# A change to a kernel

A Trainium2 kernel in Tile for eight cores. Each change is traced through the code before it is run; then its result is given, and at the end why.

## The inputs

From the reference program:

~~~python
kernel_name = 'mk_prb_d1_jaxref_r4_21e582'
~~~

The reference program's inputs, by name, type and shape, before any split over the cores:

~~~text
L0_attn_x: bfloat16 [4, 1024, 256]
L0_attn_Wq: bfloat16 [256, 256]
L0_attn_bq: bfloat16 [256]
L0_attn_Wk: bfloat16 [256, 256]
L0_attn_bk: bfloat16 [256]
L0_attn_Wv: bfloat16 [256, 256]
L0_attn_bv: bfloat16 [256]
L0_attn_Wo: bfloat16 [256, 256]
L0_attn_bo: bfloat16 [256]
L0_ffn_Wr: bfloat16 [256, 8]
L0_ffn_W1: bfloat16 [8, 256, 1024]
L0_ffn_b1: bfloat16 [8, 1024]
L0_ffn_W2: bfloat16 [8, 1024, 256]
L0_ffn_b2: bfloat16 [8, 256]
~~~

## The kernel

This version passes the check below. Parts that the changes do not touch are left out, as marked.

~~~python
import numpy as np
import ml_dtypes
from contextlib import ExitStack
from concourse import mybir
import concourse.bass as bass
F32 = mybir.dt.float32
BF = mybir.dt.bfloat16
I32 = mybir.dt.int32
U32 = mybir.dt.uint32
ACT = mybir.ActivationFunctionType
ALU = mybir.AluOpType
AX = mybir.AxisListType
ET = mybir.EngineType
GROUPS = [list(range(8))]
ALL8 = ("core_a", "core_b", "hbm")
GELU_AT = 40
BOUND = (70.0 * 16.0) ** 2
def input_shard_spec():
    return {
        "L0_ffn_W1": (ALL8, None, None),
        "L0_ffn_b1": (ALL8, None),
        "L0_ffn_W2": (ALL8, None, None),
        "L0_ffn_b2": (ALL8, None),
    }
def _constants():
    b = ml_dtypes.bfloat16
    p = np.arange(128)
    ident = np.eye(128)
    upper = (p[:, None] < p[None, :]).astype(np.float32)
    iota = np.broadcast_to(p[None, :], (128, 128))
    perm = np.zeros((2, 128, 128))
# ... lines 32 to 39 left out
    cb = np.concatenate([ident, upper, iota, perm[0], perm[1], blk, col, row], axis=1)
    cf = np.zeros((128, 96), np.float32)
# ... lines 42 to 60 left out
    rope = np.tile(rope, (8, 1, 1))
    return cb.astype(b), cf, rope.astype(b)
def kernel(tc, ins, outs):
    nc = tc.nc
    V, S, P, T, D = nc.vector, nc.scalar, nc.gpsimd, nc.tensor, nc.sync
    x_all = ins["L0_attn_x"][:, :, :].flatten_outer_dims()
# ... lines 67 to 72 left out
    NOSYNC = mybir.DependencyInfo(mybir.DependencyClass.NoSync, mybir.DependencyReason.DATA)
    with ExitStack() as es:
        sb = es.enter_context(tc.sbuf_pool(name="sb", bufs=1))
        wk = es.enter_context(tc.sbuf_pool(name="wk", bufs=3))
        nmp = es.enter_context(tc.sbuf_pool(name="nm", bufs=1))
        pp = es.enter_context(tc.sbuf_pool(name="pp", bufs=8))
        dr = es.enter_context(tc.tile_pool(name="dr", bufs=1, space=bass.MemoryType.DRAM))
        psS = es.enter_context(tc.psum_pool(name="psS", bufs=2))
        psA = es.enter_context(tc.psum_pool(name="psA", bufs=1))
        psM = es.enter_context(tc.psum_pool(name="psM", bufs=2))
        psC = es.enter_context(tc.psum_pool(name="psC", bufs=1))
        x8 = sb.tile([128, 8, 256], BF, name="x8")
        cb = sb.tile([128, 768], BF, name="cb")
        ident, upper, iota = cb[:, 0:128], cb[:, 128:256], cb[:, 256:384]
        perm = [cb[:, 384:512], cb[:, 512:640]]
        blk = cb[:, 640:672]
        wr = sb.tile([128, 2, 8], BF, name="wr")
        W = {nm: sb.tile([128, 2, 256], BF, name="w_" + nm) for nm in ("Wq", "Wk", "Wv")}
        WS = {nm: sb.tile([128, 2, 256], BF, name="ws_" + nm) for nm in ("Wq", "Wk")}
        brow = sb.tile([3, 256], BF, name="brow")
        brs = sb.tile([3, 256], BF, name="brs")
        rope = sb.tile([128, 2, 1024], BF, name="rope")
        cf = sb.tile([128, 96], F32, name="cf")
        bos = sb.tile([1, 2, 256], BF, name="bos")
        wo = sb.tile([128, 2, 256], BF, name="wo")
        w1 = sb.tile([128, 2, 1024], BF, name="w1")
        w2 = sb.tile([128, 8, 256], BF, name="w2")
        b1h = sb.tile([128, 8], BF, name="b1h")
        mhalf = sb.tile([128, 4], F32, name="mhalf")
        ones = sb.tile([128, 128], BF, name="ones")
        mv = sb.tile([128, 8, 2], F32, name="mv")
        rstd = sb.tile([128, 8], F32, name="rstd")
        nmr = sb.tile([128, 8], F32, name="nmr")
        xn = sb.tile([128, 8, 256], BF, name="xn")
        xnT = sb.tile([128, 2, 1024], BF, name="xnT")
        xT = sb.tile([128, 2, 512], BF, name="xT")
        warm = sb.tile([128, 2], F32, name="warm")
        bc = sb.tile([128, 2, 6], F32, name="bc")
        bvs = sb.tile([128, 2], BF, name="bvs")
        a2a_i = sb.tile([128, 8, 12], F32, name="a2a_i")
        a2a_o = sb.tile([128, 8, 12], F32, name="a2a_o")
        pay = sb.tile([128, 32, 7], BF, name="pay")
        one64 = sb.tile([128, 64], F32, name="one64")
        vv = sb.tile([128, 8, 16, 32], BF, name="vv")
        dense = dr.tile([4096, 256], BF, name="dense")
        z = sb.tile([128, 2048], BF, name="z")
        mxc = sb.tile([128, 2], F32, name="mxc")
        def wload(eng, tile, nm):
            eng.dma_start(out=tile[:], in_=ins[nm][:, :].rearrange("(c p) n -> p c n", p=128))
        def swap_pairs(copy, dst, src):
            a = src.rearrange("p (n two) -> p n two", two=2)
            o = dst.rearrange("p (n two) -> p n two", two=2)
            for i in range(2):
                copy(o[:, :, i], a[:, :, 1 - i])
        def flat(t):
            return t[:].rearrange("p c n -> p (c n)")
        def bn(t):
            st = wk.tile([128, 6], F32, name="st")
            V.bn_stats(st[:], x8[:, t, :])
            return st
        def aggr(t, st):
            V.bn_aggr(mv[:, t, :], st[:])
        def inv_std(hh):
            ve = wk.tile([128, 4], F32, name="ve")
            sl = slice(4 * hh, 4 * hh + 4)
            V.tensor_scalar(ve[:], mv[:, sl, 1], 1e-5, None, op0=ALU.add)
            P.tensor_tensor(rstd[:, sl], ve[:], mhalf[:], op=ALU.pow)
        def stats(hh):
            ts = range(4 * hh, 4 * hh + 4)
            prev = None
            for t in ts:
                st = bn(t)
                if prev is not None:
                    aggr(t - 1, prev)
                prev = st
            aggr(4 * hh + 3, prev)
            inv_std(hh)
        def neg_mean(hh, eng):
            sl = slice(4 * hh, 4 * hh + 4)
            if eng is V:
                V.scalar_tensor_tensor(nmr[:, sl], in0=mv[:, sl, 0], scalar=-1.0, in1=rstd[:, sl], op0=ALU.mult, op1=ALU.mult)
            else:
                P.tensor_tensor(nmr[:, sl], mv[:, sl, 0], rstd[:, sl], op=ALU.mult)
                P.tensor_scalar(nmr[:, sl], nmr[:, sl], -1.0, None, op0=ALU.mult)
        def xnorm(t, eng):
            eng.tensor_scalar(xn[:, t, :], x8[:, t, :], rstd[:, t:t + 1], nmr[:, t:t + 1], op0=ALU.mult, op1=ALU.add)
        def transposes(pool, tag, src, t0, copies):
            pt = pool.tile([128, 2, 512], BF, name=tag)
            for t in range(4):
                for c in range(2):
                    T.transpose(pt[:, c, 128 * t:128 * t + 128], src[:, t0 + t, 128 * c:128 * c + 128], ident)
            for c, copy in enumerate(copies):
                copy(c, pt)
        order = es.enter_context(ExitStack())
        order.enter_context(tc.manual_schedule(engines={ET.DVE, ET.Pool, ET.Activation, ET.SP}))
        if True:
# ... lines 169 to 172 left out
            wload(S, W["Wk"], "L0_attn_Wk")
            for i, nm in enumerate(("bq", "bk", "bv")):
                D.dma_start(out=brow[i:i + 1, :], in_=ins["L0_attn_" + nm][:].rearrange("(o n) -> o n", o=1))
            V.memset(warm[:], 0.0)
            P.memset(mhalf[:], -0.5)
            P.memset(ones[:], 1.0)
            P.memset(mxc[:], 0.0)
            P.memset(one64[:], 1.0)
            S.activation(warm[:, 0:1], warm[:, 1:2], ACT.Exp)
            D.dma_start(out=rope[:], in_=rope_d[:, :, bass.ds(half * 512, 1024)])
            D.dma_start(out=cf[:], in_=cf_d[:, :])
            D.dma_start(out=x8[:, 4:8, :], in_=x_all[bass.ds((pid // 2) * 1024 + (1 - half) * 512, 512), :].rearrange("(t p) d -> p t d", p=128))
            wload(D, W["Wv"], "L0_attn_Wv")
            D.dma_start(out=b1h[:], in_=ins["L0_ffn_b1"][0, :].rearrange("(p c) -> p c", p=128))
            D.dma_start(out=bos[:, 0, :], in_=ins["L0_attn_bo"][:].rearrange("(o n) -> o n", o=1))
            D.dma_start(out=bos[:, 1, :], in_=ins["L0_ffn_b2"][:, :])
            wload(D, wo, "L0_attn_Wo")
            D.dma_start(out=w1[:], in_=ins["L0_ffn_W1"][0, :, :].rearrange("(c p) n -> p c n", p=128))
            D.dma_start(out=w2[:], in_=ins["L0_ffn_W2"][0, :, :].rearrange("(p c) n -> p c n", p=128))
# ... lines 192 to 195 left out
            lg = psC.tile([128, 5, 8], F32, name="c")
# ... lines 197 to 201 left out
            bps = psM.tile([128, 2, 6], F32, name="m")
# ... lines 203 to 207 left out
            csum = wk.tile([128, 1, 8], F32, name="csum")
            lo = sb.tile([128, 4, 8], F32, name="lo")
            mx = wk.tile([128, 4], F32, name="mx")
            sm = wk.tile([128, 4], F32, name="sm")
            rc = wk.tile([128, 4], F32, name="rc")
            ex = sb.tile([128, 4, 8], F32, name="ex")
# ... lines 214 to 232 left out
            transposes(psS, "s", xn, 0, [lambda c, pt: S.copy(xnT[:, 0, 0:512], pt[:, 0, :]), lambda c, pt: V.tensor_copy(xnT[:, 1, 0:512], pt[:, 1, :])])
            with tc.collective(replica_groups=GROUPS, shared_outs=[a2a_o[:]], sems=1) as cc:
                (r,) = cc.sems
                inc = cc.remote_dma_broadcast_einops(a2a_o[:], a2a_i[:], remote_sem=r, rearrange="R p S f -> S p R f")
                cc.wait_inc(r, inc, acquire=[a2a_o[:]])
            stats(1)
            neg_mean(1, P)
            for t in range(4, 8):
                xnorm(t, P)
            P.memset(vv[:, :, :, 16:32], 1.0)
            P.memset(z[:], 0.0)
            for i in range(4):
                D.dma_start(out=dense[:].rearrange("(p q) d -> p (q d)", p=128)[:, i * 2048:(i + 1) * 2048], in_=z[:])
        NS = [4, 2, 4, 2]
        kg = [sb.tile([128, 1024], BF, name="kg%d" % g) for g in range(4)]
        qs = [sb.tile([128, NS[g], 512], BF, name="qs%d" % g) for g in range(4)]
        qf = [sb.tile([128, 512], BF, name="qf%d" % t) for t in range(2)]
        kf = [sb.tile([128, 1024], BF, name="kf%d" % t) for t in range(2)]
        tt = {}
        def proj(nm, t, sl, pool, act=False):
            n = sl.stop - sl.start
            if pool is psS:
                pab = psS.tile([128, 2, 512], F32, name="s")
                pa, pb = pab[:, 0, 0:n], pab[:, 1, 0:n]
            elif n == 256:
                pab = psM.tile([128, 2, 256], F32, name="m")
                pa, pb = pab[:, 0, :], pab[:, 1, :]
            else:
                pa = psM.tile([128, 512], F32, name="m")[:]
                pb = psM.tile([128, 512], F32, name="m")[:]
            for wt, ps in ((W["W" + nm], pa), (WS["W" + nm], pb)):
                for c in range(2):
                    T.matmul(ps, lhsT=wt[:, c, 128 * t:128 * t + 128], rhs=xnT[:, c, sl], start=(c == 0), stop=(c == 1))
            t1 = wk.tile([128, 512], BF, name="t1")[:, 0:n]
            t2 = wk.tile([128, 512], BF, name="t2")[:, 0:n]
            i = "qkv".index(nm)
            tt[nm] = (t1, t2)
            for k, (ps, to) in enumerate(((pa, t1), (pb, t2))):
                bias = bc[:, t, 3 * k + i:3 * k + i + 1]
                if act:
                    S.activation(to, ps, ACT.Identity, bias=bias)
                    V.tensor_tensor(to, to, rope[:, k, sl], op=ALU.mult)
                else:
                    V.scalar_tensor_tensor(to, in0=ps, scalar=bias, in1=rope[:, k, sl], op0=ALU.add, op1=ALU.mult)
                yield
        def kproj(t, hh, pool, eng, act=False):
            sl = slice(512 * hh, 512 * hh + 512)
            yield from proj("k", t, sl, pool, act)
            t1, t2 = tt["k"]
            eng.tensor_tensor(kf[t][:, sl], t1, t2, op=ALU.add)
            if eng is V:
                yield
            for a in range(2):
                eng.tensor_scalar(kg[2 * t + a][:, sl], kf[t][:, sl], cf[:, a:a + 1], cf[:, 2 + a:3 + a], op0=ALU.mult, op1=ALU.add)
                if eng is V:
                    yield
        def qproj(t, qb, pool):
            sl = slice(256 * qb, 256 * qb + 256)
            yield from proj("q", t, sl, pool)
            t1, t2 = tt["q"]
            V.tensor_tensor(qf[t][:, sl], t1, t2, op=ALU.add)
            yield
            n = 0
            for a in range(2):
                g = 2 * t + a
                for s in range(NS[g]):
                    c = (8 + 4 * a + s) if NS[g] == 4 else (4 + 2 * a + s)
                    V.tensor_scalar(qs[g][:, s, sl], qf[t][:, sl], cf[:, c:c + 1], None, op0=ALU.mult)
                    n += 1
                    if n % 2 == 0:
                        yield
        def vproj(k2):
            ps = psM.tile([128, 2, 256], F32, name="m")
            for i in range(2):
                for c in range(2):
                    T.matmul(ps[:, i, :], lhsT=xnT[:, c, 128 * (2 * k2 + i):128 * (2 * k2 + i) + 128], rhs=W["Wv"][:, c, :], start=(c == 0), stop=(c == 1))
            V.tensor_copy(vv[:, 2 * k2:2 * k2 + 2, :, 0:16], ps[:].rearrange("p k (h i) -> p k h i", h=16))
            yield
        def other_half():
            transposes(psM, "m", xn, 4, [lambda c, pt: S.copy(xnT[:, :, 512:1024], pt[:])])
            return iter(())
        def chain(*makers):
            for m in makers:
                yield from m()
        filler = chain(
            lambda: vproj(0), lambda: vproj(1), lambda: kproj(0, 1, psM, P), lambda: vproj(2), lambda: vproj(3),
            lambda: qproj(1, 0, psM), lambda: kproj(1, 0, psM, P), lambda: kproj(1, 1, psM, P),
            lambda: qproj(0, 1, psM), lambda: qproj(1, 1, psM))
        def fill(n=1):
            for _ in range(n):
                next(filler, None)
        def run(g):
            for _ in g:
                pass
        run(kproj(0, 0, psS, V, act=True))
        run(qproj(0, 0, psS))
        other_half()
        sc = sb.tile([128, 8, 4], F32, name="sc")
        V.tensor_copy(sc[:], a2a_o[:, :, 0:4])
        scv = sc[:].rearrange("p r t -> p (r t)")
        hi_i = sb.tile([128, 32], I32, name="hi_i")
        lo_i = sb.tile([128, 32], I32, name="lo_i")
        V.tensor_single_scalar(hi_i[:], scv.bitcast(I32), 15, op=ALU.logical_shift_right)
        V.tensor_single_scalar(lo_i[:], scv.bitcast(I32), 32767, op=ALU.bitwise_and)
        key1 = sb.tile([128, 32], F32, name="key1")
        V.tensor_copy(key1[:], hi_i[:])
        key2 = sb.tile([128, 32], F32, name="key2")
        V.tensor_copy(key2[:], lo_i[:])
        b732 = [128, 7, 32]
        def search(key, name):
            thr = sb.tile([128, 1], F32, name=name)
            V.memset(thr[:], 0.0)
            for k in range(5):
                st = cf[:, 16 + 7 * k:23 + 7 * k]
                ge = wk.tile(b732, BF, name="ge")
                V.scalar_tensor_tensor(ge[:], in0=key[:].unsqueeze(1).to_broadcast(b732), scalar=thr[:], in1=st.unsqueeze(2).to_broadcast(b732), op0=ALU.subtract, op1=ALU.is_ge)
                cnt = wk.tile([128, 7], BF, name="cnt")
                with nc.allow_low_precision("counts up to 32 are exact in bf16"):
                    V.tensor_reduce(cnt[:], ge[:], axis=AX.X, op=ALU.add)
                tot = psC.tile([128, 7], F32, name="c")
                T.matmul(tot[:], lhsT=ones[:], rhs=cnt[:], start=True, stop=True)
                fill()
                junk = wk.tile([128, 7], F32, name="junk")
                n = wk.tile([128, 1], F32, name="n")
                V.tensor_scalar(junk[:], tot[:], 1023.5, None, op0=ALU.is_ge, op1=ALU.add, accum_out=n[:])
                V.scalar_tensor_tensor(thr[:], in0=n[:], scalar=float(2 ** (12 - 3 * k)), in1=thr[:], op0=ALU.mult, op1=ALU.add)
            return thr
        h_t = search(key1, "h_t")
        dlt = sb.tile([128, 32], F32, name="dlt")
        V.tensor_scalar(dlt[:], key1[:], h_t[:], 1.0, op0=ALU.subtract, op1=ALU.min)
        V.tensor_scalar(dlt[:], dlt[:], -1.0, 32768.0, op0=ALU.max, op1=ALU.mult)
        V.tensor_tensor(key2[:], key2[:], dlt[:], op=ALU.add)
        l_t = search(key2, "l_t")
        ind = sb.tile([128, 2, 32], BF, name="ind")
        V.tensor_scalar(ind[:, 0, :], key2[:], l_t[:], None, op0=ALU.is_gt)
        V.tensor_scalar(ind[:, 1, :], key2[:], l_t[:], None, op0=ALU.is_equal)
        indf = ind[:].rearrange("p a c -> p (a c)")
        pf = psC.tile([128, 2, 64], F32, name="c")
        T.matmul(pf[:, 0, :], lhsT=upper, rhs=indf, start=True, stop=True)
        T.matmul(pf[:, 1, :], lhsT=ones[:], rhs=indf, start=True, stop=True)
        cs = sb.tile([128, 64], F32, name="cs")
        fill()
        V.tensor_tensor_scan(cs[:], one64[:], pf[:, 1, :], initial=0.0, op0=ALU.mult, op1=ALU.add)
        V.tensor_tensor(cs[:], cs[:], pf[:, 1, :], op=ALU.subtract)
        V.tensor_tensor(cs[:], cs[:], pf[:, 0, :], op=ALU.add)
        V.scalar_tensor_tensor(cs[:], in0=cs[:], scalar=-4096.0, in1=indf, op0=ALU.add, op1=ALU.mult)
        posi = sb.tile([128, 32], I32, name="posi")
        V.scalar_tensor_tensor(posi[:], in0=cs[:, 0:32], scalar=4096.0, in1=cs[:, 32:64], op0=ALU.add, op1=ALU.add)
        pl_i = sb.tile([128, 2, 32], I32, name="pl_i")
        V.tensor_single_scalar(pl_i[:, 0, :], posi[:], 127, op=ALU.bitwise_and)
        V.tensor_single_scalar(pl_i[:, 1, :], posi[:], 7, op=ALU.logical_shift_right)
        fill()
        plf = sb.tile([128, 2, 32], BF, name="plf")
        V.tensor_copy(plf[:], pl_i[:])
        pay3 = pay[:].rearrange("p (r t) k -> p r t k", r=8)
        P.tensor_copy(pay[:, :, 0], cb[:, 704:736])
        P.tensor_copy(pay[:, :, 1], cb[:, 672:704])
        P.tensor_copy(pay3[:, :, :, 2], a2a_o[:, :, 0:4])
        for k in range(2):
            src = a2a_o[:, :, 4 + 4 * k:8 + 4 * k]
            P.tensor_copy(pay3[:, :, :, 3 + 2 * k], src)
            P.tensor_tensor(pay3[:, :, :, 4 + 2 * k], src, pay3[:, :, :, 3 + 2 * k], op=ALU.subtract)
        ohh = sb.tile([128, 32, 8], BF, name="ohh")
        V.tensor_tensor(ohh[:], plf[:, 1, :].unsqueeze(2).to_broadcast([128, 32, 8]), iota[:, 0:8].unsqueeze(1).to_broadcast([128, 32, 8]), op=ALU.is_equal)
        rhs = sb.tile([128, 32, 7, 8], BF, name="rhs")
        idp = psC.tile([128, 56], F32, name="c")
        for q in range(4):
            cs8 = slice(8 * q, 8 * q + 8)
            b88 = [128, 8, 7, 8]
            V.tensor_tensor(rhs[:, cs8], pay[:, cs8].unsqueeze(3).to_broadcast(b88), ohh[:, cs8].unsqueeze(2).to_broadcast(b88), op=ALU.mult)
            oh = wk.tile([128, 8, 128], BF, name="oh")
            b8 = [128, 8, 128]
            V.tensor_tensor(oh[:], plf[:, 0, cs8].unsqueeze(2).to_broadcast(b8), iota.unsqueeze(1).to_broadcast(b8), op=ALU.is_equal)
            for i in range(8):
                c = 8 * q + i
                T.matmul(idp[:], lhsT=oh[:, i, :], rhs=rhs[:, c, :, :].rearrange("p k h -> p (k h)"), start=(c == 0), stop=(c == 31))
        ids = sb.tile([128, 7, 8], F32, name="ids")
        V.tensor_copy(ids[:], idp[:].rearrange("p (k h) -> p k h", k=7))
        tok = sb.tile([128, 8], U32, name="tok")
        V.scalar_tensor_tensor(tok[:], in0=ids[:, 1, :], scalar=128.0, in1=ids[:, 0, :], op0=ALU.mult, op1=ALU.add)
        gat = ids[:, 2, :]
        rn = sb.tile([128, 2, 8], F32, name="rn")
        V.tensor_tensor(rn[:], ids[:, 3:7:2, :], ids[:, 4:7:2, :], op=ALU.add)
        run(filler)
        P.tensor_copy(bvs[:], bc[:, :, 2])
        nk = psM.tile([128, 512], F32, name="m")
        nq = psM.tile([64, 512], F32, name="m")
        for t in range(2):
            for hh in range(2):
                sq = wk.tile([128, 512], BF, name="sq")
                P.tensor_tensor(sq[:], kf[t][:, 512 * hh:512 * hh + 512], kf[t][:, 512 * hh:512 * hh + 512], op=ALU.mult)
                o = 64 * t + 32 * hh
                T.matmul(nk[o:o + 32, :], lhsT=blk, rhs=sq[:], start=True, stop=True)
            sq = wk.tile([128, 512], BF, name="sq")
# ... lines 427 to 430 left out
        mxb = sb.tile([128, 2], BF, name="mxb")
        V.tensor_scalar(mxb[:], mxc[:], 1e18, None, op0=ALU.min)
        mt = psM.tile([1, 2, 128], F32, name="m")
        for i in range(2):
            T.matmul(mt[:, i, :], lhsT=mxb[:, i:i + 1], rhs=ident, start=True, stop=True)
        m2 = sb.tile([1, 2], F32, name="m2")
        V.tensor_reduce(m2[:], mt[:], axis=AX.X, op=ALU.max)
        flag = sb.tile([1, 1], I32, name="flag")
        V.tensor_scalar(flag[:], m2[:, 0:1], m2[:, 1:2], BOUND, op0=ALU.mult, op1=ALU.is_gt)
        fl = nc.values_load(flag[0:1, 0:1], engines=[ET.PE, ET.Activation, ET.DVE], min_val=0, max_val=1)
        oT = [[sb.tile([128, 2, 256], BF, name="oT%d%d" % (qb, t)) for t in range(2)] for qb in range(2)]
        shuf = [16 + i % 16 for i in range(32)]
        state = {"last": None, "acc": None, "pend": []}
        def scores(qb, g, kc):
            s = psS.tile([128, 4, 256], F32, name="s")
            for b in range(2):
                lo_, hi_ = (0, 128) if NS[g] == 4 else (64 * b, 64 * b + 64)
                sl = slice(2 * b, 2 * b + 2) if NS[g] == 4 else slice(0, 2)
                T.matmul(s[:, 2 * b:2 * b + 2, :], lhsT=kg[g][lo_:hi_, 128 * kc:128 * kc + 128], rhs=qs[g][lo_:hi_, sl, 256 * qb:256 * qb + 256], start=True, stop=True)
            p = pp.tile([128, 4, 256], BF, name="p")
            state["last"] = S.activation(p[:], s[:], ACT.Exp, scale=0.0625)
            state["pend"].append((qb, g, kc, p))
        def pv():
            qb, g, kc, p = state["pend"].pop(0)
            t, a = g // 2, g % 2
            if a == 0 and kc == 0:
                state["acc"] = psA.tile([128, 2, 256], F32, name="acc")
            acc = state["acc"]
            for j in range(4):
                i = T.matmul(acc[32 * j:32 * j + 32, a, :], lhsT=vv[:, kc, 8 * t + 2 * j + a, :], rhs=p[:, j, :], start=(a == 0 and kc == 0), stop=(kc == 7), skip_group_check=True)
                if kc == 0 and a == 0:
                    state[j] = i
                if kc == 0 and a == 1:
                    tc.add_manual_dep(i.ins, state[j].ins.name, NOSYNC, reason="the bank's first write clears its flags")
            if a == 1 and kc == 7:
                normalise(qb, t, acc)
        def normalise(qb, t, acc):
            accs = nmp.tile([128, 512], F32, name="accs")
            V.tensor_copy(accs[:], acc[:].rearrange("p a n -> p (a n)"))
            rs = nmp.tile([128, 512], F32, name="rs")
            V.stream_shuffle(rs[:], accs[:], mask=shuf)
            r32 = nmp.tile([128, 512], F32, name="r32")
            V.reciprocal(r32[:], rs[:])
            V.tensor_tensor(oT[qb][t][:].rearrange("p a n -> p (a n)"), accs[:], r32[:], op=ALU.mult)
        def attend(units, hook=None):
            for i, u in enumerate(units):
                scores(*u)
                if len(state["pend"]) >= 4:
                    pv()
                    pv()
                if hook is not None:
                    hook(i)
        def flush():
            while state["pend"]:
                pv()
        def units(qb):
            return [(qb, 2 * t + a, kc) for t in range(2) for kc in range(8) for a in range(2)]
        attend(units(0))
        flush()
        order.close()
        with tc.If(fl > 0):
            for g in range(4):
                a, ns = g % 2, NS[g]
                for qt in range(4):
                    mxr = wk.tile([128, 4], F32, name="mxr")
                    for j in range(4):
                        s = psS.tile([128, 1024], F32, name="s")
# ... lines 498 to 501 left out
                    neg = wk.tile([128, 4, 2], BF, name="neg")
                    V.tensor_scalar(neg[:, :, 0], mxr[:], -1.0, None, op0=ALU.mult)
                    V.scalar_tensor_tensor(neg[:, :, 1], in0=mxr[:], scalar=-1.0, in1=neg[:, :, 0], op0=ALU.mult, op1=ALU.subtract)
                    for s_ in range(ns):
                        pad = wk.tile([128, 4, 32], BF, name="pad")
# ... lines 507 to 509 left out
                        tr = psM.tile([128, 128], F32, name="m")
                        T.matmul(tr[:], lhsT=pad[:].rearrange("p j i -> p (j i)"), rhs=ident, start=True, stop=True)
                        sl = qs[g][:, s_, 128 * qt:128 * qt + 128]
                        V.tensor_tensor(sl, sl, tr[:], op=ALU.add)
            attend(units(0))
            flush()
        resid = sb.tile([128, 4, 256], F32, name="resid")
        cvec = sb.tile([128, 256], F32, name="cvec")
        cps = psM.tile([128, 256], F32, name="m")
        for c in range(2):
            T.matmul(cps[:], lhsT=bvs[:, c:c + 1].to_broadcast([128, 128]), rhs=wo[:, c, :], start=(c == 0), stop=False)
        T.matmul(cps[:], lhsT=ones[0:1, :], rhs=bos[:, 0, :], start=False, stop=True)
        V.tensor_copy(cvec[:], cps[:])
        for t in range(4):
            P.tensor_tensor(resid[:, t, :], cvec[:], x8[:, t, :], op=ALU.add)
        wog = sb.tile([128, 4, 256], BF, name="wog")
        for t in range(2):
            ps = psM.tile([128, 2, 256], F32, name="m")
            for a in range(2):
                T.matmul(ps[:, a, :], lhsT=perm[a], rhs=wo[:, t, :], start=True, stop=True)
            V.tensor_copy(wog[:, 2 * t:2 * t + 2, :], ps[:])
        xs = [sb.tile([128, 256], BF, name="xs%d" % s) for s in range(8)]
        XT = sb.tile([128, 2, 1024], BF, name="XT")
        for s in range(8):
            P.indirect_dma_start(out=xs[s][:], out_offset=None, in_=x_all, in_offset=bass.IndirectOffsetOnAxis(ap=tok[:, s:s + 1], axis=0))
        b1s = sb.tile([128, 8], F32, name="b1s")
        V.tensor_copy(b1s[:], b1h[:])
        hT = sb.tile([128, 8, 1024], BF, name="hT")
        rsb = sb.tile([128, 8, 4, 256], BF, name="rsb")
        def prep(s):
            xg = wk.tile([128, 256], BF, name="xg")
            V.tensor_scalar(xg[:], xs[s][:], rn[:, 0, s:s + 1], rn[:, 1, s:s + 1], op0=ALU.mult, op1=ALU.add)
            pt = psM.tile([128, 2, 128], BF, name="m")
            for c in range(2):
                T.transpose(pt[:, c, :], xg[:, 128 * c:128 * c + 128], ident)
            V.tensor_copy(XT[:, :, 128 * s:128 * s + 128], pt[:])
        def ffn_up():
            prev = state["last"]
            for c in range(8):
                u = psS.tile([128, 1024], F32, name="s")
                for h in range(2):
                    for k in range(2):
                        T.matmul(u[:, 512 * h:512 * h + 512], lhsT=w1[:, k, c:1024:8], rhs=XT[:, k, 512 * h:512 * h + 512], start=(k == 0), stop=(k == 1))
                i = S.activation(hT[:, c, :], u[:], ACT.Gelu, bias=b1s[:, c:c + 1])
                tc.add_manual_dep(i.ins, prev.ins.name, NOSYNC, reason="table order")
                prev = i
            return prev
        scat = []
        def down(s):
            y = psM.tile([128, 256], F32, name="m")
            for c in range(8):
                T.matmul(y[:], lhsT=hT[:, c, 128 * s:128 * s + 128], rhs=w2[:, c, :], start=(c == 0), stop=False)
            T.matmul(y[:], lhsT=ones[0:1, :], rhs=bos[:, 1, :], start=False, stop=True)
            ys = sb.tile([128, 256], BF, name="ys%d" % s)
            V.tensor_scalar(ys[:], y[:], gat[:, s:s + 1], None, op0=ALU.mult)
            i = P.indirect_dma_start(out=dense[:], out_offset=bass.IndirectOffsetOnAxis(ap=tok[:, s:s + 1], axis=0), in_=ys[:], in_offset=None)
            for q in scat:
                tc.declare_no_dep(i.ins, q.ins, reason="slots hold distinct tokens")
            scat.append(i)
        def combine():
            with tc.collective(replica_groups=GROUPS, shared_outs=[rsb[:]], shared_ins=[dense[:]], sems=1) as cc:
                (r,) = cc.sems
                inc = cc.remote_dma_broadcast_einops(rsb[:], dense[:], remote_sem=r, rearrange="R (S t p) n -> S p R t n", sizes=dict(t=4, p=128))
                cc.wait_inc(r, inc, acquire=[rsb[:]])
        fps = {}
        def out_pre(qb):
            ps = psM.tile([128, 2, 256], F32, name="m")
            fps[qb] = ps
            for i in range(2):
                for r in range(8):
                    T.matmul(ps[:, i, :], lhsT=ident, rhs=rsb[:, r, 2 * qb + i, :], start=(i == 0 and r == 0), stop=False, skip_group_check=True)
        of = outs[0][:, :, :].flatten_outer_dims().rearrange("(r t p) d -> p r t d", r=8, t=4, p=128)
        def out_post(qb):
            ps = fps[qb]
            for t in range(2):
                for a in range(2):
                    for i in range(2):
                        T.matmul(ps[:, i, :], lhsT=oT[qb][t][:, a, 128 * i:128 * i + 128], rhs=wog[:, 2 * t + a, :], start=False, stop=(t == 1 and a == 1), skip_group_check=True)
            fin = sb.tile([128, 2, 256], BF, name="fin%d" % qb)
            V.tensor_tensor(fin[:], ps[:], resid[:, 2 * qb:2 * qb + 2, :], op=ALU.add)
            every = sb.tile([128, 8, 512], BF, name="every%d" % qb)
            with tc.collective(replica_groups=GROUPS, shared_outs=[every[:]], sems=1) as cc:
                (r,) = cc.sems
                inc = cc.remote_dma_broadcast_einops(every[:], fin[:].rearrange("p t d -> p (t d)"), remote_sem=r, repeat="R p f -> S p R f")
                cc.wait_inc(r, inc, acquire=[every[:]])
            for r in range(8):
                (D if r % 2 else S).dma_start(out=of[:, r, 2 * qb:2 * qb + 2], in_=every[:, r, :].rearrange("p (t d) -> p t d", t=2))
        for s in range(8):
            prep(s)
        def hook(i):
            n = 32 + i + 1
            if n == GELU_AT:
                state["glast"] = ffn_up()
            if n == GELU_AT + 1:
                tc.add_manual_dep(state["last"].ins, state["glast"].ins.name, NOSYNC, reason="table order")
            if GELU_AT < n <= GELU_AT + 8:
                down(n - GELU_AT - 1)
            if n == GELU_AT + 8:
                combine()
        attend(units(1), hook)
        out_pre(0)
        out_post(0)
        out_pre(1)
        flush()
        out_post(1)
~~~

## The check

Each version is built for the chip and then run in the instruction-level simulator with its race detector on. The run must end, and the outputs must be finite and agree with the reference within bounds. A version can fail by a data race, a semaphore race, a deadlock, NaN or inf, wrong values, a read of memory that it has not written, or a refusal by the build. The simulator fills memory that was never written with NaN and refuses most reads of bytes that still belong to an earlier tile. Tile gives a tile its slot at its first write; tiles of one tag take their slots in the order in which the code first writes them, while other ready work may be reordered; a deadlock over slots is found when the kernel is built.

## Change 1, to the kernel above

~~~diff
--- before.py
+++ after.py
@@ -1,3 +1,4 @@
+from collections import deque
 import numpy as np
 import ml_dtypes
 from contextlib import ExitStack
@@ -13,7 +14,7 @@
 ET = mybir.EngineType
 GROUPS = [list(range(8))]
 ALL8 = ("core_a", "core_b", "hbm")
-GELU_AT = 40
+N_A = 40
 BOUND = (70.0 * 16.0) ** 2
 def input_shard_spec():
     return {
@@ -178,6 +179,8 @@
             P.memset(ones[:], 1.0)
             P.memset(mxc[:], 0.0)
             P.memset(one64[:], 1.0)
+            P.memset(z[:], 0.0)
+            P.memset(vv[:, :, :, 16:32], 1.0)
             S.activation(warm[:, 0:1], warm[:, 1:2], ACT.Exp)
             D.dma_start(out=rope[:], in_=rope_d[:, :, bass.ds(half * 512, 1024)])
             D.dma_start(out=cf[:], in_=cf_d[:, :])
@@ -239,8 +242,6 @@
             neg_mean(1, P)
             for t in range(4, 8):
                 xnorm(t, P)
-            P.memset(vv[:, :, :, 16:32], 1.0)
-            P.memset(z[:], 0.0)
             for i in range(4):
                 D.dma_start(out=dense[:].rearrange("(p q) d -> p (q d)", p=128)[:, i * 2048:(i + 1) * 2048], in_=z[:])
         NS = [4, 2, 4, 2]
@@ -280,27 +281,18 @@
             yield from proj("k", t, sl, pool, act)
             t1, t2 = tt["k"]
             eng.tensor_tensor(kf[t][:, sl], t1, t2, op=ALU.add)
-            if eng is V:
-                yield
             for a in range(2):
                 eng.tensor_scalar(kg[2 * t + a][:, sl], kf[t][:, sl], cf[:, a:a + 1], cf[:, 2 + a:3 + a], op0=ALU.mult, op1=ALU.add)
-                if eng is V:
-                    yield
-        def qproj(t, qb, pool):
+        def qproj(t, qb, pool, eng):
             sl = slice(256 * qb, 256 * qb + 256)
             yield from proj("q", t, sl, pool)
             t1, t2 = tt["q"]
-            V.tensor_tensor(qf[t][:, sl], t1, t2, op=ALU.add)
-            yield
-            n = 0
+            eng.tensor_tensor(qf[t][:, sl], t1, t2, op=ALU.add)
             for a in range(2):
                 g = 2 * t + a
                 for s in range(NS[g]):
                     c = (8 + 4 * a + s) if NS[g] == 4 else (4 + 2 * a + s)
-                    V.tensor_scalar(qs[g][:, s, sl], qf[t][:, sl], cf[:, c:c + 1], None, op0=ALU.mult)
-                    n += 1
-                    if n % 2 == 0:
-                        yield
+                    eng.tensor_scalar(qs[g][:, s, sl], qf[t][:, sl], cf[:, c:c + 1], None, op0=ALU.mult)
         def vproj(k2):
             ps = psM.tile([128, 2, 256], F32, name="m")
             for i in range(2):
@@ -308,25 +300,88 @@
                     T.matmul(ps[:, i, :], lhsT=xnT[:, c, 128 * (2 * k2 + i):128 * (2 * k2 + i) + 128], rhs=W["Wv"][:, c, :], start=(c == 0), stop=(c == 1))
             V.tensor_copy(vv[:, 2 * k2:2 * k2 + 2, :, 0:16], ps[:].rearrange("p k (h i) -> p k h i", h=16))
             yield
-        def other_half():
-            transposes(psM, "m", xn, 4, [lambda c, pt: S.copy(xnT[:, :, 512:1024], pt[:])])
-            return iter(())
-        def chain(*makers):
-            for m in makers:
-                yield from m()
-        filler = chain(
-            lambda: vproj(0), lambda: vproj(1), lambda: kproj(0, 1, psM, P), lambda: vproj(2), lambda: vproj(3),
-            lambda: qproj(1, 0, psM), lambda: kproj(1, 0, psM, P), lambda: kproj(1, 1, psM, P),
-            lambda: qproj(0, 1, psM), lambda: qproj(1, 1, psM))
+        queue = deque()
         def fill(n=1):
-            for _ in range(n):
-                next(filler, None)
+            while n > 0 and queue:
+                if next(queue[0], queue) is queue:
+                    queue.popleft()
+                else:
+                    n -= 1
         def run(g):
             for _ in g:
                 pass
+        oT = [[sb.tile([128, 2, 256], BF, name="oT%d%d" % (qb, t)) for t in range(2)] for qb in range(2)]
+        shuf = [16 + i % 16 for i in range(32)]
+        state = {"last": None, "acc": None, "n": 0}
+        pend = deque()
+        ALLU = [(0, 2 * t + a, kc) for t in range(2) for kc in range(8) for a in range(2)]
+        ALLU += [(1, a, kc) for kc in range(8) for a in range(2)]
+        ALLU += [(1, 2 + a, kc) for a in range(2) for kc in range(8)]
+        def scores(qb, g, kc):
+            s = psS.tile([128, 4, 256], F32, name="s")
+            for b in range(2):
+                lo_, hi_ = (0, 128) if NS[g] == 4 else (64 * b, 64 * b + 64)
+                sl = slice(2 * b, 2 * b + 2) if NS[g] == 4 else slice(0, 2)
+                T.matmul(s[:, 2 * b:2 * b + 2, :], lhsT=kg[g][lo_:hi_, 128 * kc:128 * kc + 128], rhs=qs[g][lo_:hi_, sl, 256 * qb:256 * qb + 256], start=True, stop=True)
+            p = pp.tile([128, 4, 256], BF, name="p")
+            state["last"] = S.activation(p[:], s[:], ACT.Exp, scale=0.0625)
+            pend.append((qb, g, kc, p))
+        def pv(redo=False):
+            qb, g, kc, p = pend.popleft()
+            t, a = g // 2, g % 2
+            if a == 0 and kc == 0 and not redo:
+                state["acc"] = psA.tile([128, 2, 256], F32, name="acc")
+            acc = state["acc"]
+            for j in range(4):
+                i = T.matmul(acc[32 * j:32 * j + 32, a, :], lhsT=vv[:, kc, 8 * t + 2 * j + a, :], rhs=p[:, j, :], start=(a == 0 and kc == 0), stop=(kc == 7), skip_group_check=True)
+                if kc == 0 and a == 0:
+                    state[j] = i
+                if kc == 0 and a == 1:
+                    tc.add_manual_dep(i.ins, state[j].ins.name, NOSYNC, reason="the bank's first write clears its flags")
+            if kc == 7 and (qb, t) == (1, 1):
+                run(normalise(qb, t, acc, a, a + 1))
+            elif kc == 7 and a == 1:
+                g = normalise(qb, t, acc, 0, 2)
+                if redo or qb == 1:
+                    run(g)
+                else:
+                    queue.appendleft(g)
+        def normalise(qb, t, acc, a0, a1):
+            n = 256 * (a1 - a0)
+            accs = nmp.tile([128, 512], F32, name="accs")
+            rs = nmp.tile([128, 512], F32, name="rs")
+            r32 = nmp.tile([128, 512], F32, name="r32")
+            src = acc[:, a0:a1, :].rearrange("p a n -> p (a n)")
+            if n == 512:
+                V.tensor_copy(accs[:, 0:n], src)
+                src = accs[:, 0:n]
+                yield
+            V.stream_shuffle(rs[:, 0:n], src, mask=shuf)
+            yield
+            for c in range(0, n, 128):
+                V.reciprocal(r32[:, c:c + 128], rs[:, c:c + 128])
+                yield
+            V.tensor_tensor(oT[qb][t][:, a0:a1, :].rearrange("p a n -> p (a n)"), src, r32[:, 0:n], op=ALU.mult)
+            yield
+        def att(n=1, redo=False):
+            for _ in range(n):
+                if state["n"] == len(ALLU):
+                    return
+                scores(*ALLU[state["n"]])
+                state["n"] += 1
+                if len(pend) >= 4:
+                    pv(redo)
+                    pv(redo)
+        def flush(redo=False):
+            while pend:
+                pv(redo)
         run(kproj(0, 0, psS, V, act=True))
-        run(qproj(0, 0, psS))
-        other_half()
+        run(qproj(0, 0, psS, V))
+        att(1)
+        transposes(psM, "m", xn, 4, [lambda c, pt: S.copy(xnT[:, :, 512:1024], pt[:])])
+        att(1)
+        queue.extend([vproj(0), kproj(0, 1, psM, P), vproj(1), vproj(2), qproj(1, 0, psM, P), kproj(1, 0, psM, P), vproj(3),
+                      kproj(1, 1, psM, P), qproj(0, 1, psM, P), qproj(1, 1, psM, P)])
         sc = sb.tile([128, 8, 4], F32, name="sc")
         V.tensor_copy(sc[:], a2a_o[:, :, 0:4])
         scv = sc[:].rearrange("p r t -> p (r t)")
@@ -352,11 +407,20 @@
                 tot = psC.tile([128, 7], F32, name="c")
                 T.matmul(tot[:], lhsT=ones[:], rhs=cnt[:], start=True, stop=True)
                 fill()
+                att(2)
                 junk = wk.tile([128, 7], F32, name="junk")
                 n = wk.tile([128, 1], F32, name="n")
                 V.tensor_scalar(junk[:], tot[:], 1023.5, None, op0=ALU.is_ge, op1=ALU.add, accum_out=n[:])
                 V.scalar_tensor_tensor(thr[:], in0=n[:], scalar=float(2 ** (12 - 3 * k)), in1=thr[:], op0=ALU.mult, op1=ALU.add)
             return thr
+        pay3 = pay[:].rearrange("p (r t) k -> p r t k", r=8)
+        P.tensor_copy(pay[:, :, 0], cb[:, 704:736])
+        P.tensor_copy(pay[:, :, 1], cb[:, 672:704])
+        P.tensor_copy(pay3[:, :, :, 2], a2a_o[:, :, 0:4])
+        for k in range(2):
+            src = a2a_o[:, :, 4 + 4 * k:8 + 4 * k]
+            P.tensor_copy(pay3[:, :, :, 3 + 2 * k], src)
+            P.tensor_tensor(pay3[:, :, :, 4 + 2 * k], src, pay3[:, :, :, 3 + 2 * k], op=ALU.subtract)
         h_t = search(key1, "h_t")
         dlt = sb.tile([128, 32], F32, name="dlt")
         V.tensor_scalar(dlt[:], key1[:], h_t[:], 1.0, op0=ALU.subtract, op1=ALU.min)
@@ -372,6 +436,7 @@
         T.matmul(pf[:, 1, :], lhsT=ones[:], rhs=indf, start=True, stop=True)
         cs = sb.tile([128, 64], F32, name="cs")
         fill()
+        att(2)
         V.tensor_tensor_scan(cs[:], one64[:], pf[:, 1, :], initial=0.0, op0=ALU.mult, op1=ALU.add)
         V.tensor_tensor(cs[:], cs[:], pf[:, 1, :], op=ALU.subtract)
         V.tensor_tensor(cs[:], cs[:], pf[:, 0, :], op=ALU.add)
@@ -382,16 +447,9 @@
         V.tensor_single_scalar(pl_i[:, 0, :], posi[:], 127, op=ALU.bitwise_and)
         V.tensor_single_scalar(pl_i[:, 1, :], posi[:], 7, op=ALU.logical_shift_right)
         fill()
+        att(1)
         plf = sb.tile([128, 2, 32], BF, name="plf")
         V.tensor_copy(plf[:], pl_i[:])
-        pay3 = pay[:].rearrange("p (r t) k -> p r t k", r=8)
-        P.tensor_copy(pay[:, :, 0], cb[:, 704:736])
-        P.tensor_copy(pay[:, :, 1], cb[:, 672:704])
-        P.tensor_copy(pay3[:, :, :, 2], a2a_o[:, :, 0:4])
-        for k in range(2):
-            src = a2a_o[:, :, 4 + 4 * k:8 + 4 * k]
-            P.tensor_copy(pay3[:, :, :, 3 + 2 * k], src)
-            P.tensor_tensor(pay3[:, :, :, 4 + 2 * k], src, pay3[:, :, :, 3 + 2 * k], op=ALU.subtract)
         ohh = sb.tile([128, 32, 8], BF, name="ohh")
         V.tensor_tensor(ohh[:], plf[:, 1, :].unsqueeze(2).to_broadcast([128, 32, 8]), iota[:, 0:8].unsqueeze(1).to_broadcast([128, 32, 8]), op=ALU.is_equal)
         rhs = sb.tile([128, 32, 7, 8], BF, name="rhs")
@@ -403,6 +461,8 @@
             oh = wk.tile([128, 8, 128], BF, name="oh")
             b8 = [128, 8, 128]
             V.tensor_tensor(oh[:], plf[:, 0, cs8].unsqueeze(2).to_broadcast(b8), iota.unsqueeze(1).to_broadcast(b8), op=ALU.is_equal)
+            fill()
+            att(2)
             for i in range(8):
                 c = 8 * q + i
                 T.matmul(idp[:], lhsT=oh[:, i, :], rhs=rhs[:, c, :, :].rearrange("p k h -> p (k h)"), start=(c == 0), stop=(c == 31))
@@ -413,8 +473,12 @@
         gat = ids[:, 2, :]
         rn = sb.tile([128, 2, 8], F32, name="rn")
         V.tensor_tensor(rn[:], ids[:, 3:7:2, :], ids[:, 4:7:2, :], op=ALU.add)
-        run(filler)
-        P.tensor_copy(bvs[:], bc[:, :, 2])
+        xs = [sb.tile([128, 256], BF, name="xs%d" % s) for s in range(8)]
+        XT = sb.tile([128, 2, 1024], BF, name="XT")
+        for s in range(8):
+            P.indirect_dma_start(out=xs[s][:], out_offset=None, in_=x_all, in_offset=bass.IndirectOffsetOnAxis(ap=tok[:, s:s + 1], axis=0))
+        fill(2)
+        att(2)
         nk = psM.tile([128, 512], F32, name="m")
         nq = psM.tile([64, 512], F32, name="m")
         for t in range(2):
@@ -437,56 +501,30 @@
         V.tensor_reduce(m2[:], mt[:], axis=AX.X, op=ALU.max)
         flag = sb.tile([1, 1], I32, name="flag")
         V.tensor_scalar(flag[:], m2[:, 0:1], m2[:, 1:2], BOUND, op0=ALU.mult, op1=ALU.is_gt)
+        b1s = sb.tile([128, 8], F32, name="b1s")
+        V.tensor_copy(b1s[:], b1h[:])
+        hT = sb.tile([128, 8, 1024], BF, name="hT")
+        rsb = sb.tile([128, 8, 4, 256], BF, name="rsb")
+        def prep(s):
+            xg = wk.tile([128, 256], BF, name="xg")
+            V.tensor_scalar(xg[:], xs[s][:], rn[:, 0, s:s + 1], rn[:, 1, s:s + 1], op0=ALU.mult, op1=ALU.add)
+            pt = psM.tile([128, 2, 128], BF, name="m")
+            for c in range(2):
+                T.transpose(pt[:, c, :], xg[:, 128 * c:128 * c + 128], ident)
+            V.tensor_copy(XT[:, :, 128 * s:128 * s + 128], pt[:])
+        P.tensor_copy(bvs[:], bc[:, :, 2])
+        for s in range(8):
+            prep(s)
+            fill(2)
+            if state["n"] < N_A:
+                att(1)
+        while queue:
+            fill()
+        att(N_A - state["n"])
+        flush()
+        while queue:
+            fill()
         fl = nc.values_load(flag[0:1, 0:1], engines=[ET.PE, ET.Activation, ET.DVE], min_val=0, max_val=1)
-        oT = [[sb.tile([128, 2, 256], BF, name="oT%d%d" % (qb, t)) for t in range(2)] for qb in range(2)]
-        shuf = [16 + i % 16 for i in range(32)]
-        state = {"last": None, "acc": None, "pend": []}
-        def scores(qb, g, kc):
-            s = psS.tile([128, 4, 256], F32, name="s")
-            for b in range(2):
-                lo_, hi_ = (0, 128) if NS[g] == 4 else (64 * b, 64 * b + 64)
-                sl = slice(2 * b, 2 * b + 2) if NS[g] == 4 else slice(0, 2)
-                T.matmul(s[:, 2 * b:2 * b + 2, :], lhsT=kg[g][lo_:hi_, 128 * kc:128 * kc + 128], rhs=qs[g][lo_:hi_, sl, 256 * qb:256 * qb + 256], start=True, stop=True)
-            p = pp.tile([128, 4, 256], BF, name="p")
-            state["last"] = S.activation(p[:], s[:], ACT.Exp, scale=0.0625)
-            state["pend"].append((qb, g, kc, p))
-        def pv():
-            qb, g, kc, p = state["pend"].pop(0)
-            t, a = g // 2, g % 2
-            if a == 0 and kc == 0:
-                state["acc"] = psA.tile([128, 2, 256], F32, name="acc")
-            acc = state["acc"]
-            for j in range(4):
-                i = T.matmul(acc[32 * j:32 * j + 32, a, :], lhsT=vv[:, kc, 8 * t + 2 * j + a, :], rhs=p[:, j, :], start=(a == 0 and kc == 0), stop=(kc == 7), skip_group_check=True)
-                if kc == 0 and a == 0:
-                    state[j] = i
-                if kc == 0 and a == 1:
-                    tc.add_manual_dep(i.ins, state[j].ins.name, NOSYNC, reason="the bank's first write clears its flags")
-            if a == 1 and kc == 7:
-                normalise(qb, t, acc)
-        def normalise(qb, t, acc):
-            accs = nmp.tile([128, 512], F32, name="accs")
-            V.tensor_copy(accs[:], acc[:].rearrange("p a n -> p (a n)"))
-            rs = nmp.tile([128, 512], F32, name="rs")
-            V.stream_shuffle(rs[:], accs[:], mask=shuf)
-            r32 = nmp.tile([128, 512], F32, name="r32")
-            V.reciprocal(r32[:], rs[:])
-            V.tensor_tensor(oT[qb][t][:].rearrange("p a n -> p (a n)"), accs[:], r32[:], op=ALU.mult)
-        def attend(units, hook=None):
-            for i, u in enumerate(units):
-                scores(*u)
-                if len(state["pend"]) >= 4:
-                    pv()
-                    pv()
-                if hook is not None:
-                    hook(i)
-        def flush():
-            while state["pend"]:
-                pv()
-        def units(qb):
-            return [(qb, 2 * t + a, kc) for t in range(2) for kc in range(8) for a in range(2)]
-        attend(units(0))
-        flush()
         order.close()
         with tc.If(fl > 0):
             for g in range(4):
@@ -511,38 +549,25 @@
                         T.matmul(tr[:], lhsT=pad[:].rearrange("p j i -> p (j i)"), rhs=ident, start=True, stop=True)
                         sl = qs[g][:, s_, 128 * qt:128 * qt + 128]
                         V.tensor_tensor(sl, sl, tr[:], op=ALU.add)
-            attend(units(0))
-            flush()
+            state["n"] = 0
+            att(N_A, redo=True)
+            flush(redo=True)
         resid = sb.tile([128, 4, 256], F32, name="resid")
         cvec = sb.tile([128, 256], F32, name="cvec")
-        cps = psM.tile([128, 256], F32, name="m")
-        for c in range(2):
-            T.matmul(cps[:], lhsT=bvs[:, c:c + 1].to_broadcast([128, 128]), rhs=wo[:, c, :], start=(c == 0), stop=False)
-        T.matmul(cps[:], lhsT=ones[0:1, :], rhs=bos[:, 0, :], start=False, stop=True)
-        V.tensor_copy(cvec[:], cps[:])
-        for t in range(4):
-            P.tensor_tensor(resid[:, t, :], cvec[:], x8[:, t, :], op=ALU.add)
         wog = sb.tile([128, 4, 256], BF, name="wog")
-        for t in range(2):
-            ps = psM.tile([128, 2, 256], F32, name="m")
-            for a in range(2):
-                T.matmul(ps[:, a, :], lhsT=perm[a], rhs=wo[:, t, :], start=True, stop=True)
-            V.tensor_copy(wog[:, 2 * t:2 * t + 2, :], ps[:])
-        xs = [sb.tile([128, 256], BF, name="xs%d" % s) for s in range(8)]
-        XT = sb.tile([128, 2, 1024], BF, name="XT")
-        for s in range(8):
-            P.indirect_dma_start(out=xs[s][:], out_offset=None, in_=x_all, in_offset=bass.IndirectOffsetOnAxis(ap=tok[:, s:s + 1], axis=0))
-        b1s = sb.tile([128, 8], F32, name="b1s")
-        V.tensor_copy(b1s[:], b1h[:])
-        hT = sb.tile([128, 8, 1024], BF, name="hT")
-        rsb = sb.tile([128, 8, 4, 256], BF, name="rsb")
-        def prep(s):
-            xg = wk.tile([128, 256], BF, name="xg")
-            V.tensor_scalar(xg[:], xs[s][:], rn[:, 0, s:s + 1], rn[:, 1, s:s + 1], op0=ALU.mult, op1=ALU.add)
-            pt = psM.tile([128, 2, 128], BF, name="m")
+        def residual():
+            cps = psM.tile([128, 256], F32, name="m")
             for c in range(2):
-                T.transpose(pt[:, c, :], xg[:, 128 * c:128 * c + 128], ident)
-            V.tensor_copy(XT[:, :, 128 * s:128 * s + 128], pt[:])
+                T.matmul(cps[:], lhsT=bvs[:, c:c + 1].to_broadcast([128, 128]), rhs=wo[:, c, :], start=(c == 0), stop=False)
+            T.matmul(cps[:], lhsT=ones[0:1, :], rhs=bos[:, 0, :], start=False, stop=True)
+            V.tensor_copy(cvec[:], cps[:])
+            for t in range(4):
+                P.tensor_tensor(resid[:, t, :], cvec[:], x8[:, t, :], op=ALU.add)
+            for t in range(2):
+                ps = psM.tile([128, 2, 256], F32, name="m")
+                for a in range(2):
+                    T.matmul(ps[:, a, :], lhsT=perm[a], rhs=wo[:, t, :], start=True, stop=True)
+                V.tensor_copy(wog[:, 2 * t:2 * t + 2, :], ps[:])
         def ffn_up():
             prev = state["last"]
             for c in range(8):
@@ -594,19 +619,25 @@
                 cc.wait_inc(r, inc, acquire=[every[:]])
             for r in range(8):
                 (D if r % 2 else S).dma_start(out=of[:, r, 2 * qb:2 * qb + 2], in_=every[:, r, :].rearrange("p (t d) -> p t d", t=2))
+        state["glast"] = ffn_up()
+        def unit():
+            first = state["n"] == N_A
+            scores(*ALLU[state["n"]])
+            state["n"] += 1
+            if first:
+                tc.add_manual_dep(state["last"].ins, state["glast"].ins.name, NOSYNC, reason="table order")
+            if len(pend) >= 4:
+                pv()
+                pv()
         for s in range(8):
-            prep(s)
-        def hook(i):
-            n = 32 + i + 1
-            if n == GELU_AT:
-                state["glast"] = ffn_up()
-            if n == GELU_AT + 1:
-                tc.add_manual_dep(state["last"].ins, state["glast"].ins.name, NOSYNC, reason="table order")
-            if GELU_AT < n <= GELU_AT + 8:
-                down(n - GELU_AT - 1)
-            if n == GELU_AT + 8:
-                combine()
-        attend(units(1), hook)
+            unit()
+            down(s)
+        combine()
+        unit()
+        unit()
+        residual()
+        while state["n"] < len(ALLU):
+            unit()
         out_pre(0)
         out_post(0)
         out_pre(1)
~~~

### Trace

1. Hunks in order.
 - `deque` import; `GELU_AT` becomes `N_A = 40`.
 - The memsets of `z` and `vv[:, :, :, 16:32]` move to the start of the Pool program.
 - `kproj` and `qproj` lose their own yields; `qproj` takes an engine.
 - `chain`/`filler` become a deque `queue`, from which `fill` now draws; `scores`, `pv`, `normalise`, `att` (before: `attend`) and `flush` move up. Tags: psS `s`, pp `p`, psA `acc`, nmp `accs`/`rs`/`r32`.
 - The `other_half` transposes go between two `att(1)` calls; the queue is filled with ten generators in a new order.
 - `att(2)` after `fill()` in each search round; further `fill`/`att` in the selection code and the four `q` rounds.
 - `pay` copies, the gathers into `xs`, `b1s` and `prep` move up; `run(filler)` is replaced by later drains.
 - The `If` body redoes 40 units; `residual()`, `ffn_up()` and `unit()` are regrouped at the end.

2. Memsets. `P.memset(z[:], 0.0)` and the ones of `vv` still precede the `dense` DMAs and every read of `vv`. The two operands are SBUF, legal for Pool. The ones fill only columns 16:32 of each head; columns 0:16 depend on `vproj`. Nothing is lost here.

3. Pool as `eng` in `qproj`. `t1`, `t2`, `qf`, `qs` and `cf` are all SBUF tiles; the PSUM operands `ps` stay with V in `proj`. The Trainium skill's PSUM page bars GpSimd from PSUM, and no operand here breaks that. Closed.

4. How many trips does each generator take? `proj` runs `for k, (ps, to) in enumerate(...)` with one `yield` per trip, so two yields. `kproj` now has none of its own: its `kf` and `kg` writes are emitted only on the third `next`, which ends the generator. `fill` then does `queue.popleft()` without lowering `n`, and steps the following generator once in the same call. `vproj` writes `vv` before its single yield. Fill 1 therefore emits vproj(0). Fill 2 emits the first half of kproj(0,1), fill 3 the second half. Fill 4 emits its Pool operations and vproj(1). Fill 5 emits vproj(2).

5. How far does attention get? Units alternate a for each kc: unit 0 is (0,0,0), unit 1 (0,1,0), unit 2 (0,0,1). The two `att(1)` calls leave `state["n"]` at 2 and `pend` at 2.
 - Search round k=0: fill 1, then units 2 and 3. `pend` reaches 4, so `pv` takes units 0 and 1, kc=0.
 - Round k=1: fill 2, units 4 and 5; `pv` takes units 2 and 3, kc=1.
 - Round k=2: fill 3, units 6 and 7; `pv` takes units 4 and 5, kc=2.
 - Round k=3: fill 4, units 8 and 9, kc=4; `pv` takes kc=3.

6. Are the scores of the first search fed? Units 0 to 7 use kc 0 to 3, columns 0:512 of `kg[0]` and `kg[1]`, written by `run(kproj(0, 0, psS, V, act=True))`. Units 8 and 9 read column 512 onward; kproj(0,1) finishes inside fill 4, just before them. `qs[0]` and `qs[1]` columns 0:256 come from `run(qproj(0, 0, psS, V))`. The scores hold through this search.

7. Are the `pv` reads fed? The operand is `lhsT=vv[:, kc, 8 * t + 2 * j + a, :]`, 32 columns including 0:16. vproj(0) writes `vv[:, 0:2]`, which covers kc 0 and 1. In round k=2 kc=2 is read, and its writer is vproj(1), `vv[:, 2:4, :, 0:16]`, emitted only in fill 4 of round k=3. At the read just three fills have run: vproj(0) and two halves of kproj(0,1).
 Could another line write those bytes? The earlier memset touches 16:32 only, and no other printed write of `vv` exists. Could Tile place the later copy first? Dependencies follow program order, so the copy traced afterwards becomes a write after the read and waits for it. Columns 0:16 of `vv[:, 2]` are thus read before any write.

8. Is that isolated? Search two: fill 6 is the first half of qproj(1,0), fill 7 the second; fill 8 ends it, so `qs[2]` and `qs[3]` are written, and starts kproj(1,0). Its third step comes in fill 10. Units: after search one `n` is 12; rounds k=0 and k=1 take units 12 to 15; round k=2, after fill 8, takes units 16 and 17, namely (0,2,0) and (0,3,0). Unit 16 reads `kg[2][0:128, 0:128]`. The only writer of `kg[2]` at that half is kproj(1,0), still pending, and kproj(1,1) is later again. So the entire tile `kg[2]` is read before its first write, when it has no slot yet. Round k=2 also runs `pv` on units 14 and 15, kc=7, while vproj(3) is emitted only in fill 10. The lag recurs, so step 7 is not a miscount by one.

9. Remaining places. The moved `pay` copies follow the collective and read `a2a_o` and `cb`, both written. The early gathers follow `tok`. `prep` reads `xs` and `rn` after their writes. The `N_A` bookkeeping adds up: ALLU has 32 + 16 + 16 = 64 units, and `att(N_A - state["n"])` stops at 40. With seven pending-slot uses at most, pp's eight buffers are not exceeded by the `pend` limit of 4.

10. A slot question: could `nk` and `nq`, which take both psM `m` slots, be held off by a half-done 512-column `proj` whose `pb` V reads later? The fills that precede them include `normalise` steps put at the front, so the state depends on that count. If this closes a cycle, it is found when the kernel is built, before any read is simulated; without that count it stays a secondary possibility.

11. Weighing. The reads of `vv[:, 2]` columns 0:16 and of the slotless `kg[2]` precede their writers in program order on every schedule, with no branch involved. They rank above the slot question. NaN would follow from the bytes, and a builder refusal over `kg[2]` is possible, yet the root event is a read of memory never written. The forecast is a failure of that kind.

Verdict before the run: it reads memory that it has not written, or goes out of bounds (chance of passing: 3 in 100).

### Result

The version read memory that it had not written, or went out of bounds.

~~~text
concourse.bass_interp.WorkerFailure: Worker process crashed during simulation: 1 (exit code 1), 2 (exit code 1), 3 (exit code 1), 4 (exit code 1), 5 (exit code 1), 6 (exit code 1), 7 (exit code 1), 8 (exit code 1)
Worker 1 raised RuntimeError: Attempt to read data for sbuf tensor vv_154 (id: 38) accessed memory that's partially uninitialized
(The other workers' errors are in this exception's `raised`, and on stderr.)
~~~

## Trying a fix

Step 7 of the trace found this fault: the partially uninitialized `vv_154` is `vv[:, 2]` columns 0:16, read before vproj(1). Step 8 gives the same lag for `kg[2]`; `nk` would meet unfinished `kf` too. The searches must step the queue twice per round.

~~~diff
--- before.py
+++ after.py
@@ -407,5 +407,5 @@
                 tot = psC.tile([128, 7], F32, name="c")
                 T.matmul(tot[:], lhsT=ones[:], rhs=cnt[:], start=True, stop=True)
-                fill()
+                fill(2)
                 att(2)
                 junk = wk.tile([128, 7], F32, name="junk")
~~~

vproj(1) and the end of kproj(0,1) now come in round k=1, vproj(3) and kproj(1,0) by the end of the first search, kproj(1,1) in round k=1 of the second. All projections end before `nk`, which also removes the slot question of step 10. The first `normalise` still copies `acc` before the next `acc` is written. What remains is a fault later in the kernel that the crash hid, such as in the redo or the regrouped tail. Chance of passing: 84 in 100.

The patched version passed the check.

The pass confirms that two steps per search round put the writers ahead of their reads. It was not run on a chip. The patch cures the fault but gives up some spreading: from the third `q` round to `nk`, `fill` finds an empty queue. "The searches must step the queue twice per round" is too strong: draining the needed generators ahead of the reads in `scores`, `pv` and the `nk` block is another place to mend.

## Why change 1 failed

The deciding rule is how Tile tracks accesses, in traced order: a read traced ahead of its writer gets no wait on it, and the later copy waits for the read. Before the change, `run(filler)`, ahead of all attention, protected these lines. The result on a chip would be unreliable too: whatever those columns held would enter the `acc` sums (inferred, not run).

The trace in hindsight. The forecast was right. Step 7 decided it, and its counts hold.

Step 8 is false in "Its third step comes in fill 10" and "vproj(3) is emitted only in fill 10". Unit 15's `pv`, after fill 8, puts `normalise` at the front; its seven yields take fills 9 to 15, so both come in fill 17. "the entire tile `kg[2]` is read" is false: unit 16 reads columns 0:128 of 1024. The early `kg[2]` read itself stands; in the patched version `kproj(1, 0, psM, P)` ends in the last fill of the first search, before unit 16.

Step 9 is false in "seven pending-slot uses at most": `pend` peaks at 4.

Step 10 rested partly on left-out lines; the simulation started, so the build found no slot deadlock. Step 11's possible build refusal did not occur either.

To carry over. When consumers are interleaved with producers drawn from a step-counted queue, tabulate per round which producer has been traced and which index the consumer reads, including work pushed onto the queue's front.
